# A change to a kernel

A Trainium2 kernel in raw Bass for eight cores. Each change is traced through the code before it is run; then its result is given, and at the end why.

## The inputs

From the reference program:

~~~python
kernel_name = 'mk_prb_d1_jaxref_1024_5ec320'
~~~

The reference program's inputs, by name, type and shape, before any split over the cores:

~~~text
L0_attn_x: float32 [4, 4096, 1024]
L0_attn_Wq: float32 [1024, 1024]
L0_attn_Wk: float32 [1024, 1024]
L0_attn_Wv: float32 [1024, 2048]
L0_attn_Wg: float32 [1024, 2048]
L0_attn_Wgk1: float32 [1024, 16]
L0_attn_Wgk2: float32 [16, 1024]
L0_attn_bgk2: float32 [1024]
L0_attn_Wo: float32 [2048, 1024]
L0_attn_rms_w: float32 [512]
L0_ffn_gate_W: float32 [1024, 4]
L0_ffn_gate_b: float32 [4]
L0_ffn_W1: float32 [4, 1024, 1024]
L0_ffn_b1: float32 [4, 1024]
L0_ffn_g1: float32 [4, 1024]
L0_ffn_be1: float32 [4, 1024]
L0_ffn_W2: float32 [4, 1024, 1024]
L0_ffn_b2: float32 [4, 1024]
L0_ffn_g2: float32 [4, 1024]
L0_ffn_be2: float32 [4, 1024]
~~~

## The kernel

This version passes the check below. Parts that the changes do not touch are left out, as marked.

~~~python
import contextlib
import numpy as np
import concourse.bass as bass
import concourse.mybir as mybir
from concourse.bass_utils import run_bass_kernel_spmd
F32 = mybir.dt.float32
BF16 = mybir.dt.bfloat16
I32 = mybir.dt.int32
ALU = mybir.AluOpType
ACT = mybir.ActivationFunctionType
AXL = mybir.AxisListType
D = 1024
# ... lines 13 to 16 left out
NE = 4
LR = 16
NDC = 8
# ... lines 20 to 31 left out
KB = 1024
NSLOT = 2 * NT + NE - 1
# ... lines 34 to 36 left out
class Table:
# ... lines 38 to 43 left out
        at = (self.body,) + key
        assert at not in self.new, at
        self.new[at] = value
    def get(self, key, default):
# ... lines 48 to 50 left out
        assert not self.old, f"nothing is known of {key}"
# ... lines 52 to 59 left out
    def up(self, *key, by=1):
        self.n += by
        if key:
            self.table.put((self.name,) + key, self.n)
        return self.h, by
    def here(self, *key):
        self.table.put((self.name,) + key, self.n)
    def at(self, *key):
        return self.h, self.table.get((self.name,) + key, 1)
    def last(self):
        return self.h, self.n
class Banks:
# ... lines 72 to 78 left out
    def take(self, *key):
        self.i += 1
        j = self.i % len(self.banks)
        before, self.held[j] = self.held[j], key
        self.table.put(("bank",) + key, self.banks[j])
        return self.banks[j], before
    def of(self, *key):
        return self.table.get(("bank",) + key, self.banks[0])
    def free(self, sem, *key):
        self.table.put(("freed",) + key, (sem.name, sem.n))
    def freed(self, key):
        name, n = self.table.get(("freed",) + key, ("pe_done", 1))
        return self.table.sems[name].h, n
# ... lines 92 to 96 left out
class Slots:
# ... lines 98 to 100 left out
        self.engine = engine
# ... lines 102 to 104 left out
    def load(self, key, ap, top):
        self.drop((key[0], key[1] - self.back) + key[2:])
        self.vals[key] = self.nc.values_load(
            ap, engines=(self.engine,), min_val=0, max_val=top,
            skip_runtime_bounds_check_because="computed from counts of at most 2304")
# ... lines 110 to 118 left out
    def drop_all(self):
        for key in list(self.vals):
            self.drop(key)
    def window(self, key, view, n, o=0):
        off = self.vals[key] + o
        cache = self.e.get_value_cache()
        made = self.made.setdefault(key, {})
        last = made.pop("address", None)
        if last is not None:
            self.e.free_register(cache.lookup(last).val)
        made[o] = ([off] if o else []) + [off * view.elem]
        made["address"] = off * view.elem + view.addr
        return view.ap[:, bass.ds(off, n)]
class Stages:
    def __init__(self, e):
# ... lines 134 to 139 stand in the diff
        if self.pairs:
            n = 2 * NT - self.pairs
            self.pairs -= 1
            self.scatter_pair(n)
    def skip(self, *a):
        pass
    begin = norms = load_wv = load_xp = p_T = p_gk = p_L1 = p_st = p_nm = p_scan = p_K = skip
    p_ET = p_mul = m_T = KT = OT = put = skip
    p_M = load_wv2 = load_wg = load_wq = odd_loads = m_load = m_st = m_nm = m_put = load_wv3 = skip
    odd_reset = s_W = after_state = f_put = f_T = f_loads = f_start = m_gk1 = m_route = skip
# ... lines 150 to 156 stand in the diff
        if n:
            E.p_nm(ORDER[n - 1])
    E.p_nm(ORDER[3])
    E.norms()
def walk_state(E):
    walk_norms(E)
    for n in range(4, 8):
        E.load_xp(n)
    for i in range(4):
        E.p_T(4, i)
    E.p_gk(4)
    for kc in range(4):
        E.p_L1(4, kc)
    E.p_scan(4, 0)
    for kc in range(4, NKC):
# ... lines 172 to 182 left out
    for i in range(4):
# ... lines 184 to 190 left out
        elif i == 1:
# ... lines 192 to 196 left out
        elif i == 2:
# ... lines 198 to 213 left out
    for b in (3, 2, 1, 0):
        n, m = b - 1, b - 2
        for i in range(PTILES[b]):
# ... lines 217 to 226 left out
            elif b and i < 3:
# ... lines 228 to 247 left out
            elif b == 0:
# ... lines 249 to 253 left out
            elif b == 0:
# ... lines 255 to 271 left out
    for kc in range(NKC):
# ... lines 273 to 275 left out
        elif kc == 3:
            E.m_gk1(1)
        elif kc == 5:
# ... lines 279 to 282 left out
        elif kc == 7:
# ... lines 284 to 311 left out
    for hf in range(TILES[u // 4] // 2):
        E.OT(u, hf)
    E.put(u)
def walk_G(E, b):
# ... lines 316 to 338 left out
    E.g_marked(b)
def side(E, b, h, j):
    t0 = BASE[b + 1] if b + 1 < NB else None
    if t0 is None:
# ... lines 343 to 346 left out
        elif h == 2 and j == 0:
            E.load_ogl(1)
        elif h == 2:
# ... lines 350 to 352 left out
    elif h < 2:
# ... lines 354 to 357 left out
    elif h == 2:
# ... lines 359 to 365 left out
def piece(E, b, h, j):
# ... lines 367 to 373 left out
    elif j < m:
# ... lines 375 to 435 left out
def walk_wo_start(E):
# ... lines 437 to 440 left out
    for g in range(6):
# ... lines 442 to 449 left out
        elif g == 2:
# ... lines 451 to 460 left out
    E.att_done()
def walk_wo(E, lo, hi):
    for q in range(lo, hi):
        if q == 6:
            E.load_ogl(4)
            E.load_vec(0)
        if q == 10:
            E.fit()
        E.wo_head(q)
        if q + 2 < NT:
            E.wo_load(q + 2)
        if 3 <= q < 7:
            E.load_e(0, 4 * q - 12, 4 * q - 8)
        elif 7 <= q < 11:
            E.load_e(1, 4 * q - 28, 4 * q - 24)
        elif 11 <= q < 14:
            E.load_e(2, (16 * (q - 11) + 2) // 3, (16 * (q - 10) + 2) // 3)
        for hf in range(2):
            E.wo_half(q, hf)
# ... lines 480 to 485 stand in the diff
    if own:
        E.z1(s)
    if th:
        E.th(s - 1)
    if s >= 3:
# ... lines 491 to 497 stand in the diff
    if s >= 3:
        E.y(s - 3)
    if s + 3 < n:
# ... lines 501 to 519 stand in the diff
def emit(table):
    nc = bass.Bass("TRN2", target_bir_lowering=False,
                   dynamic_dma_scratch_size=16384)
    dt = nc.dram_tensor
    def din(name, shape, dtype=F32):
        return dt(name, shape, dtype, kind="ExternalInput").ap()
    x_tm = din("x_tm", [T, D])
    xp_tm = din("xp_tm", [T, D])
    xf_tm = din("xf_tm", [512, D])
    flag = din("flag", [1, 1], I32)
    Wq = din("Wq", [D, DK])
    Wk = din("Wk", [D, DK])
    Wv = din("Wv", [D, DV])
    Wg = din("Wg", [D, DV])
    Wgk1 = din("Wgk1", [128, NDC * LR])
# ... lines 535 to 565 left out
    def at(name, shape, dtype, off):
        nbytes = int(np.prod(shape[1:])) * (2 if dtype == BF16 else 4)
        assert off + nbytes <= 212800, name
        return nc.alloc_sbuf_tensor_at(name, list(shape), dtype, offset=addr0 + off)
# ... lines 570 to 573 left out
    U = 96 * KB
# ... lines 575 to 619 left out
    r_oh = at("r_oh", [128, NSLOT], BF16, U + 98 * KB + 1536)
    e_off = [O_V, U, U + 32 * KB, O_G]
    s_we = [[view(f"s_we{l}_{dc}", [128, max(e_off) // 2 + D], BF16, l * 16 * KB + dc * 2 * KB)
# ... lines 623 to 625 left out
    s_b2 = at("s_b2", [128, D], BF16, U + 88 * KB)
# ... lines 627 to 632 left out
    s_hT = [at(f"s_hT{i}", [128, NDC, 128], BF16, U + (72 + 2 * i) * KB) for i in range(2)]
# ... lines 634 to 661 left out
    s_gbs = con("s_gbs", [128, 3, 2 * NDC], F32)
# ... lines 663 to 690 left out
    bank = [nc.alloc_psum_tensor(f"pb{i}", [128, 512], F32) for i in range(8)]
    bk = [b[:, :] for b in bank]
    bkh = [b[:, :].bitcast(BF16) for b in bank]
# ... lines 694 to 707 left out
    d_e, d_vec, d_li = sems("expert_in", NE), sems("vec_in", 3), sem("list_in")
# ... lines 709 to 716 left out
    rotZ, rotH = Banks([0, 1, 2, 3, 4, 5], table), Banks([6, 7], table)
# ... lines 718 to 756 left out
        E.flag1 = False
# ... lines 758 to 763 left out
        before = [j for j in range(b) if TILES[j] > i and (j or E.flag1)]
        return before[-1] if before else None
    class Tensor(Stages):
        def begin(self):
            self.flag = flag_of(mybir.EngineType.PE)
            self.slots = Slots(nc, self.e, mybir.EngineType.PE, 3)
        def p_T(self, b, i):
            e = self.e
            c = PBASE[b] + i
            bi, prev = rotT.take("T", b, i)
            if prev:
                e.wait_ge(*rotT.freed(prev))
# ... lines 776 to 778 left out
            for dc in range(NDC):
                t = e.transpose(out=bkh[bi][:, dc * 128:(dc + 1) * 128],
# ... lines 781 to 785 left out
        def p_gk(self, b):
            e = self.e
            N = PTILES[b] * 128
            bi, prev = rotT.take("p_gk", b)
            e.wait_ge(*rotT.freed(prev))
# ... lines 791 to 797 left out
        def p_L1(self, b, kc):
# ... lines 799 to 801 left out
            e.wait_ge(*rotT.freed(prev))
# ... lines 803 to 806 left out
        def p_ET(self, b, i):
            e = self.e
            bi, prev = rotE.take("ET", b, i)
            if prev:
                e.wait_ge(*rotE.freed(prev))
# ... lines 812 to 816 left out
        def p_K(self, b, i, j):
# ... lines 818 to 822 left out
            if prev:
                e.wait_ge(*rotK.freed(prev))
# ... lines 825 to 880 left out
        def f_T(self, tc):
            e = self.e
            bi, prev = rot.take("f_T", tc)
            if prev:
                e.wait_ge(*rot.freed(prev))
# ... lines 886 to 901 left out
        def m_T(self, tc):
            e = self.e
            bi, prev = rot.take("m_T", tc)
            if prev:
                e.wait_ge(*rot.freed(prev))
            e.wait_ge(*act.at("nrm_m", tc))
            for dc in range(NDC):
                t = e.transpose(out=bkh[bi][:, dc * 128:(dc + 1) * 128],
                                in_=s_xtm[tc % 2][:, dc * 128:(dc + 1) * 128], identity=c_id[:, :])
            t.then_inc(*pe.up("m_T", tc))
        def KT(self, u):
# ... lines 913 to 917 left out
            for k in range(2):
                for c in range(nt):
                    n = k * nt + c
                    t = e.transpose(out=bkh[3][:, n * 128:(n + 1) * 128],
# ... lines 922 to 924 left out
        def OT(self, u, hf):
            e = self.e
            bi, prev = rot.take("OT", u, hf)
            if prev:
                e.wait_ge(*rot.freed(prev))
            if hf == 0:
                e.wait_ge(*dve.at("ogs", u))
            for n in range(8):
                c, vc = 2 * hf + n // 4, n % 4
                t = e.transpose(out=bkh[bi][:, n * 128:(n + 1) * 128],
# ... lines 935 to 942 left out
        def m_gk1(self, b):
            e = self.e
            N = TILES[b] * 128
            bi, prev = rot.take("gk1", b)
            if prev:
                e.wait_ge(*rot.freed(prev))
# ... lines 949 to 956 left out
        def m_route(self, b):
            e = self.e
            nt = TILES[b]
            bi, prev = rot.take("route", b)
            if prev:
                e.wait_ge(*rot.freed(prev))
# ... lines 963 to 971 left out
        def gates(self, u):
# ... lines 973 to 975 left out
            for k in range(2):
                bi, prev = rot.take("gates", u, k)
                if prev:
                    e.wait_ge(*rot.freed(prev))
# ... lines 980 to 984 left out
        def G(self, b, h, i):
            e = self.e
            bi, prev = rot.take("G", b, h, i)
            if prev:
                e.wait_ge(*rot.freed(prev))
# ... lines 990 to 998 left out
        def g_marked(self, b):
            if b == NB - 1:
                pe.here("G all")
        def Q(self, u, k):
# ... lines 1003 to 1005 left out
            bi, prev = rot.take("Q", u, k)
            if prev:
                e.wait_ge(*rot.freed(prev))
# ... lines 1009 to 1015 left out
        def K(self, u, k):
# ... lines 1017 to 1019 left out
            bi, prev = rot.take("K", u, k)
            if prev:
                e.wait_ge(*rot.freed(prev))
# ... lines 1023 to 1029 left out
        def V(self, u, i):
            e = self.e
            b, h = u // 4, u % 4
            bi, prev = rot.take("V", u, i)
            if prev:
                e.wait_ge(*rot.freed(prev))
# ... lines 1036 to 1054 left out
        def C(self, u, c):
            e = self.e
            b, h, par = u // 4, u % 4, u % 2
            oi, prev = rotO.take("O", u, c)
            if prev:
                e.wait_ge(*rotO.freed(prev))
# ... lines 1061 to 1066 left out
            for k in range(2):
# ... lines 1068 to 1070 left out
                elif self.live(u - 4):
                    e.wait_ge(*dve.at("W", u - 4, TILES[b - 1] - 1, k))
                elif self.flag1:
# ... lines 1074 to 1077 left out
            for k in range(2):
                pi, prev = rotP.take("P", u, c, k)
                if prev:
                    e.wait_ge(*rotP.freed(prev))
                e.matmul(out=bk[pi], lhsT=s_kdT[par][:, k * TILES[b] + c, :], rhs=s_v[par][:, c, :],
                         start=True, stop=True).then_inc(*pe.up("P", u, c, k))
        def lists(self, j):
# ... lines 1085 to 1087 left out
            bi, prev = rot.take("lists")
            e.wait_ge(*rot.freed(prev))
# ... lines 1090 to 1096 left out
        def att_done(self):
            pe.here("att")
        def wo_head(self, q):
            e = self.e
            n, b, c = wo_tile(q)
            bi, prev = rot.take("head", q)
            e.wait_ge(*rot.freed(prev))
            e.matmul(out=bk[bi][:, 0:128], lhsT=s_wbx[:, NE * n:NE * n + 128], rhs=c_id[:, :],
                     start=True, stop=True).then_inc(*pe.up("head", q))
        def wo_half(self, q, dm):
# ... lines 1107 to 1109 left out
            bi, prev = rot.take("wo", q, dm)
            e.wait_ge(*rot.freed(prev))
# ... lines 1112 to 1124 left out
        def wo_done(self):
            pe.here("wo all")
            rotZ.held = [rot.held[0], rot.held[1], rot.held[2], None, None, None]
        def z1(self, s):
            e, slots = self.e, self.slots
            if s == 0:
                e.wait_ge(*dve.at("sl"))
            slots.load(("e", s), r_sl[0:1, 0, s:s + 1], NE - 1)
            self.load_w(s)
            for x, lo, hi in ((1, 0, 9), (2, 0, NT), (3, NT - BASE[1], NT + 7)):
                if lo <= s < hi:
                    with e.If(slots.vals[("e", s)] > x - 1):
                        e.wait_ge(d_e[x].h, E_ALL)
            for hf in range(2):
                bi, prev = rotZ.take("z1", s, hf)
                if prev:
                    e.wait_ge(*rotZ.freed(prev))
                if hf == 0:
                    if s == 0:
                        e.wait_ge(d_e[0].h, E_ALL)
                    for x, lo, hi in ((1, 0, 9), (2, 0, NT), (3, NT - BASE[1], NT + 7)):
                        if s == hi:
                            e.wait_ge(d_e[x].h, E_ALL)
                    e.wait_ge(*dve.at("xgT", s))
                for dc in range(NDC):
                    t = e.matmul(out=bk[bi], lhsT=s_xgT[s % 4][:, dc, :],
                                 rhs=slots.window(("w", s, hf), s_we[0][dc], 512),
                                 start=(dc == 0), stop=(dc == NDC - 1))
                t.then_inc(*pe.up("z1", s, hf))
        def load_w(self, s):
            for hf in range(2):
                self.slots.load(("w", s, hf), r_sl[0:1, 1 + hf, s:s + 1], max(e_off) // 2 + 512)
        def xpose(self, s):
            e = self.e
            bi, prev = rotH.take("xgT", s)
            if prev:
                e.wait_ge(*rotH.freed(prev))
            e.wait_ge(*d_g[s % 4].at(s))
            for dc in range(NDC):
                t = e.transpose(out=bkh[bi][:, dc * 128:(dc + 1) * 128],
                                in_=s_xg[s % 4][:, dc * 128:(dc + 1) * 128], identity=c_id[:, :])
            t.then_inc(*pe.up("xgT", s))
        def th(self, s):
            e = self.e
            bi, prev = rotH.take("th", s)
            if prev:
                e.wait_ge(*rotH.freed(prev))
            e.wait_ge(*act.at("zh", s))
            for dc in range(NDC):
# ... lines 1174 to 1196 stand in the diff
            if self.flag1:
                self.kept = [(list(r.held), r.i) for r in (rotZ, rotH)]
            else:
                for r, (was, i) in zip((rotZ, rotH), self.kept):
                    r.held, r.i = was, i
            for s in range(SB - 2, SB):
                self.load_w(s)
    class Scalar(Stages):
        def begin(self):
            self.flag = flag_of(mybir.EngineType.Activation)
        def rstd(self, mv, r, name, c):
            e = self.e
            e.wait_ge(*dve.at("aggr" + name, c))
            e.activation(out=r, in_=mv[:, 1:2], func=ACT.Ln,
                         bias=c_cv[:, 0:1]).then_inc(*act.up())
# ... lines 1212 to 1224 left out
        def p_T(self, b, i):
# ... lines 1226 to 1231 left out
            e.activation(out=p_xT[:, b % 2, :, i * 128:(i + 1) * 128],
                         in_=bkh[rotT.of("T", b, i)].rearrange("p (c n) -> p c n", n=128),
                         func=ACT.Identity).then_inc(*act.up("p_xT", b, i))
            rotT.free(act, "T", b, i)
        def p_L1(self, b, kc):
# ... lines 1237 to 1241 left out
            e.activation(out=p_L[:, par, kc, 0:N], in_=bk[rotT.of("p_L1", b, kc)][:, 0:N],
                         func=ACT.Exp, scale=-1.0,
                         bias=s_nbg[:, kc:kc + 1]).then_inc(*act.up("p_L1", b, kc))
            rotT.free(act, "p_L1", b, kc)
# ... lines 1246 to 1260 left out
        def p_ET(self, b, i):
# ... lines 1262 to 1268 left out
            e.activation(out=p_ET[0][:, :], in_=bkh[3],
                         func=ACT.Identity).then_inc(*act.up("ET", b, i))
            rotE.free(act, "ET", b, i)
        def p_M(self, p, tiles, first, last):
            e = self.e
            bank0, sums = SUMS[p]
            for x in sums[::2] if last else ():
# ... lines 1276 to 1279 left out
                rot.free(act, "MT", p, x)
        def s_W(self, kc):
# ... lines 1282 to 1285 left out
            rot.free(act, "s_W", kc)
        def f_T(self, tc):
# ... lines 1288 to 1291 left out
            e.activation(out=s_xnT[1][:, :, tc * 128:(tc + 1) * 128],
                         in_=bkh[rot.of("f_T", tc)].rearrange("p (c n) -> p c n", n=128),
                         func=ACT.Identity).then_inc(*act.up("f_xT", tc))
            rot.free(act, "f_T", tc)
# ... lines 1296 to 1300 left out
        def m_nm(self, tc):
# ... lines 1302 to 1307 left out
            elif not self.flag1:
# ... lines 1309 to 1312 left out
        def m_T(self, tc):
# ... lines 1314 to 1319 left out
            e.activation(out=s_xnT[(b + 1) % 2][:, :, i * 128:(i + 1) * 128],
                         in_=bkh[rot.of("m_T", tc)].rearrange("p (c n) -> p c n", n=128),
                         func=ACT.Identity).then_inc(*act.up("xnT", tc))
            rot.free(act, "m_T", tc)
        def OT(self, u, hf):
# ... lines 1325 to 1330 left out
            e.activation(out=s_ogT[u % 2][:, 2 * hf:2 * hf + 2, :, :]
                         .rearrange("p a b n -> p (a b n)"),
                         in_=bkh[rot.of("OT", u, hf)], func=ACT.Identity
                         ).then_inc(*act.up("OT", u, hf))
            rot.free(act, "OT", u, hf)
# ... lines 1336 to 1340 left out
        def gates(self, u):
# ... lines 1342 to 1346 left out
            for k in range(2):
                kc = 2 * h + k
                e.wait_ge(*pe.at("gates", u, k))
                e.activation(out=s_L[:, k, 0:N], in_=bk[rot.of("gates", u, k)][:, 0:N],
                             func=ACT.Exp, scale=-1.0,
                             bias=s_nbg[:, kc:kc + 1]).then_inc(*act.up("gates", u, k))
                rot.free(act, "gates", u, k)
# ... lines 1354 to 1374 left out
        def G(self, b, h, i):
# ... lines 1376 to 1380 left out
            e.activation(out=s_silu[:, i, h * HDV:(h + 1) * HDV], in_=bk[rot.of("G", b, h, i)],
                         func=ACT.Silu).then_inc(*act.up("G", b, h, i))
            rot.free(act, "G", b, h, i)
        def V(self, u, i):
# ... lines 1385 to 1391 left out
            e.activation(out=s_v[u % 2][:, i, :], in_=bk[rot.of("V", u, i)],
                         func=ACT.Identity).then_inc(*act.up("V", u, i))
            rot.free(act, "V", u, i)
        def C(self, u, c):
# ... lines 1396 to 1403 left out
            e.activation(out=s_sq[:, :], in_=bk[rotO.of("O", u, c)], func=ACT.Square,
# ... lines 1405 to 1415 left out
        def att_done(self):
            act.here("att")
        def wo_load(self, q):
# ... lines 1419 to 1422 left out
            elif q >= 4:
# ... lines 1424 to 1433 left out
        def load_e(self, x, lo, hi):
# ... lines 1435 to 1437 left out
            elif x < 3:
# ... lines 1439 to 1443 left out
            elif lo == 0:
# ... lines 1445 to 1447 left out
            for i in range(lo, hi):
                l, dc = i // NDC, i % NDC
                row = (2 * x + l) * D + dc * 128
                e.dma_start(out=s_we[l][dc].ap[:, e_off[x] // 2:e_off[x] // 2 + D],
# ... lines 1452 to 1456 left out
        def r1(self, s):
            self.rstd(s_mvf[:, s % 2, :], s_rf[:, s % 2, 0:1], "1", s)
        def zh(self, s):
            e = self.e
            p = s % 2
            e.wait_ge(*dve.at("nb1", s))
            if s >= 2:
                e.wait_ge(*pe.at("th", s - 2))
            elif s == 0:
                e.wait_ge(*pe.at("wo all"))
            e.activation(out=s_zh[p][:, :], in_=s_z1[p][:, :], func=ACT.Identity,
                         scale=s_rf[:, p, 0:1],
                         bias=s_rf[:, p, 1:2]).then_inc(*act.up("zh", s))
        def relu(self, s, lo, hi):
            e = self.e
            p, bi = s % 2, rotH.of("th", s)
            if lo == 0:
                e.wait_ge(*pe.at("th", s))
                e.wait_ge(*dve.at("gb", s))
                if s >= 2:
                    e.wait_ge(*pe.at("z2", s - 2, 1))
            for dc in range(lo, hi):
                t = e.activation(out=s_hT[p][:, dc, :], in_=bkh[bi][:, dc * 128:(dc + 1) * 128],
                                 func=ACT.Relu, scale=s_gbs[:, s % 3, dc:dc + 1],
                                 bias=s_gbs[:, s % 3, NDC + dc:NDC + dc + 1])
            if hi == NDC:
                t.then_inc(*act.up("hT", s))
                rotH.free(act, "th", s)
        def stats2(self, s):
            self.rstd(s_mvf[:, 2 + s % 2, :], s_rf[:, 2 + s % 2, 0:1], "2", s)
        def norm2(self, s):
            e = self.e
            p = s % 2
            e.wait_ge(*dve.at("nb2", s))
            if s >= 2:
                e.wait_ge(*dve.at("y", s - 2))
            for hf in range(2):
                e.activation(out=s_z2[p][:, hf * 512:(hf + 1) * 512], in_=bk[rotZ.of("z2", s, hf)],
                             func=ACT.Identity, scale=s_rf[:, 2 + p, 0:1],
                             bias=s_rf[:, 2 + p, 1:2]).then_inc(*act.up("n2", s, hf))
                rotZ.free(act, "z2", s, hf)
    class Vector(Stages):
        def begin(self):
# ... lines 1500 to 1503 left out
            self.slots = Slots(nc, e, mybir.EngineType.DVE, 4)
# ... lines 1505 to 1514 left out
        def nbias(self, mv, r, out, name, c):
            self.e.scalar_tensor_tensor(out=out, in0=mv[:, 0:1], scalar=-1.0, in1=r, op0=ALU.mult,
                                        op1=ALU.mult).then_inc(*dve.up(name, c))
# ... lines 1518 to 1525 left out
        def norms(self):
            e = self.e
            e.wait_ge(d_c0.h, C0)
            e.tensor_scalar(out=s_nbg[:, :], in0=s_bgk[:, :], scalar1=-1.0, scalar2=None,
                            op0=ALU.mult).then_inc(*dve.up("nbg"))
        def p_T(self, b, i):
# ... lines 1532 to 1537 left out
            e.tensor_copy(out=p_xT[:, b % 2, :, i * 128:(i + 1) * 128],
                          in_=bkh[rotT.of("T", b, i)].rearrange("p (c n) -> p c n", n=128)
                          ).then_inc(*dve.up("p_xT", b, i))
            rotT.free(dve, "T", b, i)
        def p_gk(self, b):
# ... lines 1543 to 1545 left out
            e.tensor_copy(out=p_gk1[:, 0:N],
                          in_=bk[rotT.of("p_gk", b)][:, 0:N]).then_inc(*dve.up("p_gk1", b))
            rotT.free(dve, "p_gk", b)
        def p_scan(self, b, q):
# ... lines 1550 to 1552 left out
            for kc in range(q * 2, q * 2 + 2):
                e.tensor_tensor_scan(out=p_L[:, par, kc, 0:N],
                                     data0=c_one5[:, :].broadcast_to([128, N]),
                                     data1=p_L[:, par, kc, 0:N], initial=0.0, op0=ALU.mult,
                                     op1=ALU.add).then_inc(*dve.up())
# ... lines 1558 to 1562 left out
            else:
                e.tensor_tensor(out=car, in0=car, in1=last, op=ALU.add).then_inc(*dve.up())
# ... lines 1565 to 1567 left out
            e.tensor_scalar(out=s_nb[:, par, q * 2:q * 2 + 2], in0=car, scalar1=-1.0 / GN,
                            scalar2=None, op0=ALU.mult).then_inc(*dve.up("p_nb", b, q))
        def p_mul(self, b, i, j):
# ... lines 1571 to 1573 left out
            e.tensor_tensor(
                out=p_kdT(PBASE[b] + i)[:, j * 512:(j + 1) * 512], in0=bk[rotK.of("p_K", b, i, j)],
                in1=p_ET[i % 2][:, j * 512:(j + 1) * 512],
                op=ALU.mult).then_inc(*dve.up("p_kd", b, i, j))
            rotK.free(dve, "p_K", b, i, j)
        def p_ET(self, b, i):
# ... lines 1580 to 1586 left out
            e.tensor_copy(out=p_ET[1][:, :], in_=bkh[3]).then_inc(*dve.up("ET", b, i))
            rotE.free(dve, "ET", b, i)
        def p_M(self, p, tiles, first, last):
            e = self.e
            bank0, sums = SUMS[p]
            for x in sums[1::2] if last else ():
# ... lines 1593 to 1595 left out
                rot.free(dve, "MT", p, x)
# ... lines 1597 to 1601 left out
        def f_T(self, tc):
# ... lines 1603 to 1606 left out
            e.tensor_copy(out=s_xnT[1][:, :, tc * 128:(tc + 1) * 128],
                          in_=bkh[rot.of("f_T", tc)].rearrange("p (c n) -> p c n", n=128)
                          ).then_inc(*dve.up("f_xT", tc))
            rot.free(dve, "f_T", tc)
        def f_start(self):
# ... lines 1612 to 1616 left out
            e.tensor_scalar(out=s_rs[:, 2, 0:4], in0=s_rsp[:, 0, c:c + 4], scalar1=1.0,
                            scalar2=None, op0=ALU.add).then_inc(*dve.up())
# ... lines 1619 to 1627 left out
        def m_nm(self, tc):
# ... lines 1629 to 1631 left out
            e.tensor_scalar(out=s_rs[:, 2, tc:tc + 1], in0=s_rs[:, 0, tc:tc + 1], scalar1=1.0,
                            scalar2=None, op0=ALU.add).then_inc(*dve.up())
        def m_gk1(self, b):
# ... lines 1635 to 1637 left out
            e.tensor_copy(out=s_gk1[b % 2][:, 0:N],
                          in_=bk[rot.of("gk1", b)][:, 0:N]).then_inc(*dve.up("gk1", b))
            rot.free(dve, "gk1", b)
        def m_route(self, b):
# ... lines 1642 to 1646 left out
            e.tensor_tensor(
                out=g, in0=bk[rot.of("route", b)][:, 0:4 * nt].rearrange("p (a b) -> p a b", b=4),
                in1=s_gateb[:, :].unsqueeze(1).broadcast_to([128, nt, 4]),
                op=ALU.add).then_inc(*dve.up())
            rot.free(dve, "route", b)
            e.wait_ge(*dve.last())
            for x in range(NE):
                if x > 0:
                    e.tensor_tensor(out=s_win[:, 0:nt, x, 0:x], in0=g[:, :, 0:x],
                                    in1=g[:, :, x:x + 1].broadcast_to([128, nt, x]),
                                    op=ALU.is_ge).then_inc(*dve.up())
                if x < NE - 1:
                    e.tensor_tensor(out=s_win[:, 0:nt, x, x + 1:NE], in0=g[:, :, x + 1:NE],
                                    in1=g[:, :, x:x + 1].broadcast_to([128, nt, NE - 1 - x]),
                                    op=ALU.is_gt).then_inc(*dve.up())
            e.wait_ge(*dve.last())
            e.tensor_reduce(out=s_rk[:, 0:nt, :], in_=s_win[:, 0:nt, :, :], axis=AXL.X,
                            op=ALU.add).then_inc(*dve.up())
# ... lines 1665 to 1672 left out
            e.tensor_tensor(out=g, in0=g,
                            in1=s_m1[:, 0, 0:nt].unsqueeze(2).broadcast_to([128, nt, 4]),
                            op=ALU.subtract).then_inc(*dve.up("less top", b))
            e.wait_ge(*act.at("route", b))
            e.tensor_tensor(out=g, in0=g, in1=s_sel[:, own, :], op=ALU.mult).then_inc(*dve.up())
            e.wait_ge(*dve.last())
            e.tensor_reduce(out=s_m1[:, 1, 0:nt], in_=g, axis=AXL.X,
                            op=ALU.add).then_inc(*dve.up())
# ... lines 1681 to 1683 left out
            e.tensor_tensor(out=s_w[:, own, :], in0=g,
                            in1=s_m1[:, 1, 0:nt].unsqueeze(2).broadcast_to([128, nt, 4]),
                            op=ALU.mult).then_inc(*dve.up())
            e.wait_ge(*dve.last())
            e.tensor_copy(out=s_wb[:, own, :], in_=s_w[:, own, :]).then_inc(*dve.up("route", b))
        def scan(self, u, k):
# ... lines 1690 to 1694 left out
            e.tensor_tensor_scan(out=s_L[:, k, 0:N], data0=c_rst[:, 0:N],
                                 data1=s_L[:, k, 0:N], initial=0.0, op0=ALU.mult,
                                 op1=ALU.add).then_inc(*dve.up("scan", u, k))
        def Q(self, u, k):
# ... lines 1699 to 1705 left out
            e.tensor_tensor(out=s_qg[u % 2][:, k, 0:N], in0=bk[rot.of("Q", u, k)][:, 0:N],
                            in1=s_Eq[:, k, 0:N], op=ALU.mult).then_inc(*dve.up("Q", u, k))
            rot.free(dve, "Q", u, k)
        def K(self, u, k):
# ... lines 1710 to 1716 left out
            e.tensor_tensor(out=s_kd[u % 2][:, k, 0:N], in0=bk[rot.of("K", u, k)][:, 0:N],
                            in1=s_Em[:, k, 0:N], op=ALU.mult).then_inc(*dve.up("K", u, k))
            rot.free(dve, "K", u, k)
        def KT(self, u):
# ... lines 1721 to 1725 left out
            e.tensor_copy(out=s_kdT[par][:, 0:2 * nt, :].rearrange("p a n -> p (a n)"),
                          in_=bkh[3][:, 0:2 * nt * 128]).then_inc(*dve.up("kdT", u))
        def A(self, u):
# ... lines 1729 to 1734 left out
            e.tensor_tensor(
                out=s_AT[:, 0:nt, :],
                in0=bk[3][:, 0:nt * 128].rearrange("p (c n) -> p c n", n=128),
                in1=c_mask[:, :].unsqueeze(1).broadcast_to([128, nt, 128]),
                op=ALU.mult).then_inc(*dve.up("AT", u))
# ... lines 1740 to 1742 left out
            e.tensor_tensor(
                out=q4, in0=q4,
                in1=s_eb[:, 2 * h:2 * h + 2, BASE[b]:BASE[b] + nt].unsqueeze(3)
                .broadcast_to([128, 2, nt, 128]), op=ALU.mult).then_inc(*dve.up("qi", u))
        def C(self, u, c):
            e = self.e
            b, h, par = u // 4, u % 4, u % 2
            for k in range(2):
# ... lines 1751 to 1754 left out
                elif self.live(u - 4):
                    e.wait_ge(*dve.at("W", u - 4, TILES[b - 1] - 1, k))
                elif self.flag1:
                    e.wait_ge(*dve.at("W zero"))
                e.scalar_tensor_tensor(
                    out=s_W[:, kc, :], in0=s_W[:, kc, :],
                    scalar=s_eb[:, kc, BASE[b] + c:BASE[b] + c + 1],
                    in1=bk[rotP.of("P", u, c, k)], op0=ALU.mult,
                    op1=ALU.add).then_inc(*dve.up("W", u, c, k))
                rotP.free(dve, "P", u, c, k)
# ... lines 1765 to 1767 left out
            e.tensor_tensor(out=s_og[par][:, c, :], in0=bk[rotO.of("O", u, c)],
                            in1=s_silu[:, c, h * HDV:(h + 1) * HDV],
                            op=ALU.mult).then_inc(*dve.up("og", u, c))
            rotO.free(dve, "O", u, c)
        def out(self, u):
# ... lines 1773 to 1776 left out
            for c in range(nt):
                t = e.tensor_scalar(out=s_og[par][:, c, :], in0=s_og[par][:, c, :],
                                    scalar1=s_ssq[:, par, 1, c:c + 1], scalar2=None, op0=ALU.mult)
            t.then_inc(*dve.up("ogs", u))
        def OT(self, u, hf):
# ... lines 1782 to 1787 left out
            e.tensor_copy(out=s_ogT[u % 2][:, 0:2, :, :].rearrange("p a b n -> p (a b n)"),
                          in_=bkh[rot.of("OT", u, hf)]).then_inc(*dve.up("OT", u, hf))
            rot.free(dve, "OT", u, hf)
        def att_done(self):
# ... lines 1792 to 1794 left out
        def lists0(self):
# ... lines 1796 to 1800 left out
            ps = bk[rot.of("lists")]
# ... lines 1802 to 1805 left out
            rot.free(dve, "lists")
            e.wait_ge(*dve.last())
            for x in range(NE):
                t = e.tensor_tensor_scan(out=r_f[:, :, x],
                                         data0=c_one5[:, :].broadcast_to([128, NT]),
                                         data1=tot[:, :, x], initial=0.0, op0=ALU.mult,
                                         op1=ALU.add)
            t.then_inc(*dve.up("run"))
        def lists1(self):
            e = self.e
            e.wait_ge(*dve.at("run"))
            e.tensor_scalar(out=r_t[:, 0, :], in0=r_f[:, NT - 1, :], scalar1=127.0, scalar2=None,
                            op0=ALU.add).then_inc(*dve.up("full"))
# ... lines 1819 to 1826 left out
            e.tensor_tensor_scan(out=r_t[:, 2, :], data0=c_one5[:, :].broadcast_to([128, NE]),
                                 data1=r_t[:, 1, :], initial=0.0, op0=ALU.mult,
                                 op1=ALU.add).then_inc(*dve.up())
# ... lines 1830 to 1836 left out
            for x in range(1, NE):
# ... lines 1838 to 1842 left out
                if x == 1:
                    e.tensor_copy(out=r_sf[:, 0, :], in_=r_sf[:, 2, :])
                    e.tensor_scalar(out=r_sf[:, 1, :], in0=r_sf[:, 2, :], scalar1=step,
                                    scalar2=float(e_off[0] // 2), op0=ALU.mult,
                                    op1=ALU.add).then_inc(*dve.up())
                else:
                    e.tensor_tensor(out=r_sf[:, 0, :], in0=r_sf[:, 0, :], in1=r_sf[:, 2, :],
                                    op=ALU.add)
                    e.scalar_tensor_tensor(out=r_sf[:, 1, :], in0=r_sf[:, 2, :], scalar=step,
                                           in1=r_sf[:, 1, :], op0=ALU.mult,
                                           op1=ALU.add).then_inc(*dve.up())
        def lists2(self):
# ... lines 1855 to 1857 left out
            e.tensor_scalar(out=r_oh[:, :], in0=r_sf[:, 0, :], scalar1=c_cv[:, 3:4], scalar2=None,
                            op0=ALU.is_equal)
            e.tensor_scalar(out=r_sl[:, 2, :], in0=r_sf[:, 1, :], scalar1=512.0, scalar2=None,
                            op0=ALU.add)
            e.tensor_scalar(out=r_sl[:, 3, :], in0=r_sf[:, 0, :], scalar1=float(D), scalar2=None,
                            op0=ALU.mult)
            e.tensor_scalar(out=r_sl[:, 4, :], in0=r_sf[:, 0, :], scalar1=float(2 * NDC),
                            scalar2=None, op0=ALU.mult).then_inc(*dve.up("sl"))
        def lists3(self):
# ... lines 1867 to 1875 left out
            e.tensor_tensor(out=r_f[:, :, :], in0=r_f[:, :, :],
                            in1=own.rearrange("p (a b) -> p a b", b=4),
                            op=ALU.add).then_inc(*dve.up())
# ... lines 1879 to 1890 left out
            e.tensor_tensor(out=r_f[:, :, :], in0=r_f[:, :, :], in1=tot,
                            op=ALU.add).then_inc(*dve.up())
            e.wait_ge(*dve.last())
            e.tensor_tensor(out=r_f[:, :, :], in0=r_f[:, :, :],
                            in1=r_t[:, 3, :].unsqueeze(1).broadcast_to([128, NT, NE]), op=ALU.add)
# ... lines 1896 to 1901 left out
        def picked(self, k, is_k):
# ... lines 1903 to 1905 left out
            e.tensor_tensor(out=tot, in0=is_k[:, :, :], in1=r_f[:, :, :],
                            op=ALU.mult).then_inc(*dve.up())
            e.wait_ge(*dve.last())
            e.tensor_reduce(out=s_rsp[:, k, :], in_=tot, axis=AXL.X, op=ALU.add).then_inc(*dve.up())
            e.wait_ge(*dve.last())
            e.tensor_tensor(out=r_row[:, k, :], in0=s_rsp[:, k, :], in1=c_dump[:, k, :],
                            op=ALU.add).then_inc(*dve.up())
            e.wait_ge(*dve.last())
            e.tensor_tensor(out=tot, in0=is_k[:, :, :], in1=s_w[:, :, :],
                            op=ALU.mult).then_inc(*dve.up())
            e.wait_ge(*dve.last())
            e.tensor_reduce(out=r_pair[:, k, :, 1].bitcast(F32), in_=tot, axis=AXL.X,
                            op=ALU.add).then_inc(*dve.up())
            e.wait_ge(*dve.last())
            e.tensor_copy(out=r_pair[:, k, :, 0], in_=c_tok[:, :]).then_inc(*dve.up("pairs", k))
        def scale_wo(self, q):
            e = self.e
            e.wait_ge(d_wo[q].h, 16)
            for vc in range(4):
                t = e.tensor_scalar(out=s_wo[:, 4 * q + vc, :], in0=s_wo[:, 4 * q + vc, :],
                                    scalar1=s_rms[:, vc:vc + 1], scalar2=None, op0=ALU.mult)
            t.then_inc(*dve.up("wo", q))
        def wo_head(self, q):
# ... lines 1929 to 1932 left out
            e.tensor_copy(out=s_wT[:, q % 2, :],
                          in_=bk[rot.of("head", q)][:, 0:128]).then_inc(*dve.up("wT", q))
            rot.free(dve, "head", q)
        def wo_half(self, q, dm):
# ... lines 1937 to 1941 left out
            e.tensor_tensor(out=xs, in0=xs, in1=bk[rot.of("wo", q, dm)],
                            op=ALU.add).then_inc(*dve.up("wo out", q, dm))
            rot.free(dve, "wo", q, dm)
        def wo_done(self):
            dve.here("wo all")
        def load_v(self, s):
            self.slots.load(("v", s), r_sl[0:1, 3, s:s + 1], (NE - 1) * D)
        def z1(self, s):
            e, slots = self.e, self.slots
            if s == 0:
                e.wait_ge(*dve.at("sl"))
            self.load_v(s)
            slots.load(("g", s), r_sl[0:1, 4, s:s + 1], (NE - 1) * 2 * NDC)
            if s >= 3:
                e.wait_ge(*act.at("hT", s - 3))
            e.tensor_copy(out=s_gbs[:, s % 3, :],
                          in_=slots.window(("g", s), v_gb, 2 * NDC)).then_inc(*dve.up("gb", s))
            if s == 0:
                e.wait_ge(*pe.at("wo all"))
                e.wait_ge(*act.at("wo all"))
                e.wait_ge(*d_vec[0].at("b1"))
                for d in d_ob + d_xr:
                    e.wait_ge(*d.at("all"))
            if s >= 2:
                e.wait_ge(*act.at("zh", s - 2))
            for hf in range(2):
                e.wait_ge(*pe.at("z1", s, hf))
                e.tensor_tensor(out=s_z1[s % 2][:, hf * 512:(hf + 1) * 512],
                                in0=bk[rotZ.of("z1", s, hf)],
                                in1=slots.window(("v", s), s_b1, 512, hf * 512),
                                op=ALU.add).then_inc(*dve.up("z1", s, hf))
                rotZ.free(dve, "z1", s, hf)
        def xpose(self, s):
            e = self.e
            e.wait_ge(*pe.at("xgT", s))
            if s >= 4:
                e.wait_ge(*pe.at("z1", s - 4, 1))
            elif s == 0:
                e.wait_ge(*pe.at("wo", NT - BASE[1] - 1, 1))
            e.tensor_copy(out=s_xgT[s % 4][:, :, :].rearrange("p a n -> p (a n)"),
                          in_=bkh[rotH.of("xgT", s)]).then_inc(*dve.up("xgT", s))
            rotH.free(dve, "xgT", s)
        def stats1(self, s):
            zt = s_z1[s % 2]
# ... lines 1986 to 1991 stand in the diff
            self.nbias(s_mvf[:, p, :], s_rf[:, p, 0:1], s_rf[:, p, 1:2], "nb1", s)
        def stats2(self, s):
            e = self.e
            bn = s_bnf[:, 2 + s % 2, :]
            e.wait_ge(*pe.at("z2", s, 0))
            e.bn_stats(out=bn[:, 0:6], in_=bk[rotZ.of("z2", s, 0)])
            e.wait_ge(*pe.at("z2", s, 1))
            e.bn_stats(out=bn[:, 6:12], in_=bk[rotZ.of("z2", s, 1)]).then_inc(*dve.up())
            e.wait_ge(*dve.last())
            e.bn_aggr(out=s_mvf[:, 2 + s % 2, :], in_=bn).then_inc(*dve.up("aggr2", s))
        def norm2(self, s):
            e = self.e
            p = 2 + s % 2
            e.wait_ge(*act.at("rstd2", s))
            e.tensor_tensor(out=s_rf[:, p, 0:1], in0=s_rf[:, p, 0:1],
                            in1=s_list[:, s, 1:2].bitcast(F32), op=ALU.mult).then_inc(*dve.up())
            e.wait_ge(*dve.last())
            self.nbias(s_mvf[:, p, :], s_rf[:, p, 0:1], s_rf[:, p, 1:2], "nb2", s)
        def y(self, s):
            e = self.e
            p = s % 2
            if s == 0:
                e.wait_ge(*d_vec[2].at("g2"))
            e.wait_ge(*act.at("n2", s, 1))
            if s >= 2:
                e.wait_ge(*d_y.at(s - 2))
            e.tensor_tensor(out=s_y[p][:, :], in0=s_z2[p][:, :],
                            in1=self.slots.window(("v", s), s_g2, D),
                            op=ALU.mult).then_inc(*dve.up("y", s))
        def fresh(self):
            self.slots.drop_all()
        def slots_again(self):
            for s in range(SB - 3, SB):
                self.load_v(s)
    class Pool(Stages):
# ... lines 2027 to 2161 left out
        def load_vec(self, i):
# ... lines 2163 to 2174 left out
            for x in range(NE):
                e.dma_start(out=dst.ap[:, x * D:(x + 1) * D],
                            in_=src[x, :, :]).then_inc(*d_vec[i].up(by=16))
            d_vec[i].here(("b1", None, "g2")[i])
        def load_b2(self):
            e = self.e
            self.wait_att()
            e.dma_start(out=s_b2[:, :], in_=b2p).then_inc(*d_vec[1].up(by=16))
            d_vec[1].here("b2")
# ... lines 2184 to 2201 left out
        def y(self, s):
            e = self.e
            e.wait_ge(*dve.at("y", s))
            if s:
                e.wait_ge(*d_y.last())
            else:
                for d in d_ob:
                    e.wait_ge(*d.at("all"))
            e.indirect_dma_start(
                out=out_d, out_offset=bass.IndirectOffsetOnAxis(ap=s_list[:, s, 0:1], axis=0),
                in_=s_y[s % 2][:, :], in_offset=None,
                compute_op=ALU.add).then_inc(*d_y.up(s, by=16))
        def done(self):
# ... lines 2215 to 2218 left out
    class Sync(Stages):
# ... lines 2220 to 2293 left out
        def fit(self):
# ... lines 2295 to 2307 left out
        def done(self):
# ... lines 2309 to 2371 left out
def make_inputs(core, inp):
# ... lines 2373 to 2397 left out
    slots = np.broadcast_to(np.arange(NSLOT, dtype=np.float32)[None, :], (128, NSLOT))
# ... lines 2399 to 2443 left out
~~~

## The check

Each version is built for the chip and then run in the instruction-level simulator with its race detector on. The run must end, and the outputs must be finite and agree with the reference within bounds. A version can fail by a data race, a semaphore race, a deadlock, NaN or inf, wrong values, a read of memory that it has not written, or a refusal by the build. The simulator fills memory that was never written with NaN and refuses most reads of bytes that still belong to an earlier tile. The race detector takes semaphore waits and drains, with what follows from them, as order. Queue order serves between TensorE's matmuls and transposes, except in the row-tile case below; on another engine it does not order a compute instruction's write after an earlier compute instruction's read, whatever the distance. It also counts as data races, when nothing orders them, two engines on one PSUM bank and 32-partition quadrant, reads included; two matmuls from different row tiles of one tiling mode into one bank and quadrant; and two Pool instructions in which different Q7 cores both read or both write the same 16 partitions, the cores being counted from each operand's start partition. A wait on an engine's compute instruction covers its earlier compute instructions. Most reads of SBUF or PSUM bytes last written under another tensor's name are refused, padding included.

## Change 1, to the kernel above

~~~diff
--- before.py
+++ after.py
@@ -134,6 +134,7 @@
         self.e = e
         self.flag1 = False
         self.pairs = 0
+        self.last2 = ()
     def live(self, u):
         return u >= H or (self.flag1 and u >= 0)
     def scatter(self):
@@ -150,7 +151,7 @@
     gates = scan = gates_b = G = Q = K = V = A = C = end = out = lists = scatter_pair = load_wo = scale_wo = skip
     cast = load_ogl = wo_load = wo_head = wo_half = load_vec = load_e = load_b2 = be2 = skip
     joined = zero_rows = gather = xpose = wo_done = z1 = norm2 = stats1 = relu = th = skip
-    r1 = y = nb1 = zh = z2 = stats2 = done = slots_again = att_done = fit = g_marked = fresh = skip
+    relu_v = r1 = y = nb1 = zh = z2 = stats2 = done = slots_again = att_done = fit = g_marked = fresh = skip
 def walk_norms(E):
     for n in range(4):
         E.p_st(ORDER[n])
@@ -480,6 +481,19 @@
             E.scatter()
             E.scatter()
 def walk_step(E, s, n):
+    if s >= n - 1:
+        if s == n - 1:
+            walk_last(E, s)
+        elif s == n:
+            walk_behind(E, n)
+        else:
+            E.norm2(s - 3)
+            E.y(s - 3)
+            if s == n + 1:
+                E.z2(s - 2, 0)
+                E.z2(s - 2, 1)
+                E.stats2(s - 2)
+        return
     own, th = s < n, 1 <= s <= n
     if s + 6 < n:
         E.gather(s + 6)
@@ -491,7 +505,7 @@
         E.norm2(s - 3)
     if own:
         E.stats1(s)
-    if th and s != n - 1:
+    if th:
         E.relu(s - 1, 0, 4)
     if own:
         E.r1(s)
@@ -501,19 +515,40 @@
         E.xpose(s + 3)
     if own:
         E.nb1(s)
-    if th and s != n - 1:
+    if th:
         E.relu(s - 1, 4, NDC)
     if own:
         E.zh(s)
-    if th and s == n - 1:
-        E.relu(s - 1, 0, NDC)
-    if 2 <= s < n + 2:
-        E.z2(s - 2)
+    if s >= 2:
+        E.z2(s - 2, 0)
+        E.z2(s - 2, 1)
         E.stats2(s - 2)
     if s < 4:
         E.load_e(3, 4 * s, 4 * s + 4)
+def walk_last(E, s):
+    E.z1(s)
+    E.th(s - 1)
+    E.norm2(s - 3)
+    E.stats1(s)
+    E.r1(s)
+    E.relu_v(s - 1)
+    E.nb1(s)
+    E.y(s - 3)
+    E.zh(s)
+    E.z2(s - 2, 0)
+    E.z2(s - 2, 1)
+    E.stats2(s - 2)
+def walk_behind(E, n):
+    E.z2(n - 2, 0)
+    E.th(n - 1)
+    E.z2(n - 2, 1)
+    E.relu_v(n - 1)
+    E.norm2(n - 3)
+    E.y(n - 3)
+    E.stats2(n - 2)
 def walk_rest(E, n):
     E.slots_again()
+    E.last2 = (n - 2, n - 1)
     for s in range(SB, n + 3):
         walk_step(E, s, n)
     E.done()
@@ -1174,23 +1209,22 @@
                 t = e.transpose(out=bkh[bi][:, dc * 128:(dc + 1) * 128],
                                 in_=s_zh[s % 2][:, dc * 128:(dc + 1) * 128], identity=c_id[:, :])
             t.then_inc(*pe.up("th", s))
-        def z2(self, s):
+        def z2(self, s, hf):
             e, slots = self.e, self.slots
-            for hf in range(2):
-                bi, prev = rotZ.take("z2", s, hf)
-                if prev:
-                    e.wait_ge(*rotZ.freed(prev))
-                if hf == 0:
-                    e.wait_ge(*act.at("hT", s))
-                for dc in range(NDC):
-                    e.matmul(out=bk[bi], lhsT=s_hT[s % 2][:, dc, :],
-                             rhs=slots.window(("w", s, hf), s_we[1][dc], 512), start=(dc == 0),
-                             stop=False)
-                if s == 0 and hf == 0:
-                    e.wait_ge(*d_vec[1].at("b2"))
-                e.matmul(out=bk[bi], lhsT=r_oh[:, s:s + 1].broadcast_to([128, 128]),
-                         rhs=s_b2[:, hf * 512:(hf + 1) * 512], start=False,
-                         stop=True).then_inc(*pe.up("z2", s, hf))
+            bi, prev = rotZ.take("z2", s, hf)
+            if prev:
+                e.wait_ge(*rotZ.freed(prev))
+            if hf == 0:
+                e.wait_ge(*(dve if s in self.last2 else act).at("hT", s))
+            for dc in range(NDC):
+                e.matmul(out=bk[bi], lhsT=s_hT[s % 2][:, dc, :],
+                         rhs=slots.window(("w", s, hf), s_we[1][dc], 512), start=(dc == 0),
+                         stop=False)
+            if s == 0 and hf == 0:
+                e.wait_ge(*d_vec[1].at("b2"))
+            e.matmul(out=bk[bi], lhsT=r_oh[:, s:s + 1].broadcast_to([128, 128]),
+                     rhs=s_b2[:, hf * 512:(hf + 1) * 512], start=False,
+                     stop=True).then_inc(*pe.up("z2", s, hf))
         def fresh(self):
             self.slots.drop_all()
         def slots_again(self):
@@ -1986,6 +2020,22 @@
             self.e.wait_ge(*dve.at("z1", s, 1))
             self.stats((zt[:, 0:512], zt[:, 512:1024]), s_bnf[:, s % 2, :], s_mvf[:, s % 2, :], "1",
                        s)
+        def relu_v(self, s):
+            e = self.e
+            p, bi = s % 2, rotH.of("th", s)
+            e.wait_ge(*pe.at("th", s))
+            e.wait_ge(*dve.at("gb", s))
+            e.wait_ge(*pe.at("z2", s - 2, 1))
+            for dc in range(NDC):
+                t = e.tensor_scalar(out=s_hT[p][:, dc, :], in0=bkh[bi][:, dc * 128:(dc + 1) * 128],
+                                    scalar1=s_gbs[:, s % 3, dc:dc + 1],
+                                    scalar2=s_gbs[:, s % 3, NDC + dc:NDC + dc + 1], op0=ALU.mult,
+                                    op1=ALU.add)
+            t.then_inc(*dve.up())
+            e.wait_ge(*dve.last())
+            e.tensor_scalar(out=s_hT[p][:, :, :], in0=s_hT[p][:, :, :], scalar1=0.0, scalar2=None,
+                            op0=ALU.max).then_inc(*dve.up("hT", s))
+            rotH.free(dve, "th", s)
         def nb1(self, s):
             p = s % 2
             self.e.wait_ge(*act.at("rstd1", s))
~~~

### Trace

1. The hunks, in order.
 - `Stages.__init__`: adds `self.last2 = ()`.
 - Skip list: gains `relu_v`.
 - `walk_step`: sends s = n-1, n, n+1 and n+2 to a new branch, with new orders for n-1 and n.
 - Main path: relu loses its `s != n - 1` tests, and z2 is called per half.
 - `walk_last`, `walk_behind`: new. `walk_rest` sets `E.last2 = (n - 2, n - 1)`.
 - Tensor `z2(s, hf)`: one half per call, and the hT wait picks dve or act.
 - Vector `relu_v`: new. It touches s_hT, s_gbs, a rotH bank and dve keys.

2. Names and calls. Other engines inherit `relu_v` as `skip(self, *a)`. `last2` is set per engine object before the loop of each `walk_rest`, so a second body replaces it. The main path runs only for s < n-1, so there `own` is true and `s < n + 2` holds without a test. The removed calls `gather(s + 6)` and `xpose(s + 3)` were already off for s >= n-1, and `load_e` needs s < 4. The callers of `walk_step` for s < SB are left out, so the n they pass cannot be read.

3. Is every stage emitted exactly once?
 - At s = n-2 the main path gives z1(n-2), th(n-3), norm2(n-5), relu(n-3), y(n-5), z2(n-4).
 - `walk_last` gives z1(n-1), th(n-2), norm2(n-4), relu_v(n-2), y(n-4), zh(n-1), z2(n-3), stats2(n-3).
 - `walk_behind` gives z2(n-2), th(n-1), relu_v(n-1), norm2(n-3), y(n-3), stats2(n-2).
 - s = n+1 gives norm2(n-2), y(n-2), z2(n-1), stats2(n-1). s = n+2 gives norm2(n-1), y(n-1).
 Nothing is missing or doubled, so the assertion `at not in self.new` has no repeated "hT" or "th" free to catch.

4. Could a wait still ask for an Activation "hT" that is no longer made? The last two now come from dve. `z1(s)` waits `act.at("hT", s - 3)`, at most n-4, which Scalar still makes. `z2` chooses dve for n-2 and n-1, and act for n-3. No other printed line reads that key.

5. PSUM rotation on rotZ, six banks. The takes before `walk_behind` run z2(n-4,0), z2(n-4,1), z1(n-1,0), z1(n-1,1), z2(n-3,0), z2(n-3,1). So z2(n-2,0) takes the bank of z2(n-4,0), freed by Scalar norm2(n-4) in `walk_last`, and z2(n-2,1) takes its neighbour. z2(n-1,0) and z2(n-1,1) get the banks of z1(n-1), freed by Vector z1. Inside `walk_last`, z1(n-1) takes those of z2(n-5), freed at s = n-2, and z2(n-3) takes those of z1(n-2). Each take carries `e.wait_ge(*rotZ.freed(prev))`.

6. rotH, two banks. xpose has ended by then, so th(n-1) follows th(n-2) and th(n-3). It reuses th(n-3)'s bank, freed by Scalar relu(n-3). th(n-2) lies in the other bank, so Vector reading it does not meet the transposes of th(n-1). The Trainium skill's PSUM page makes same-bank, same-quadrant access by two engines an error; these are different banks, and each read waits `pe.at("th", s)`.

7. Is there a cycle in `walk_last`? Vector runs z1, norm2(n-4), stats1, relu_v(n-2), nb1(n-1), y(n-4), stats2(n-3). relu_v(n-2) needs th(n-2), which needs zh(n-2) from the step before, plus z2(n-4,1), also from before. nb1(n-1) needs r1(n-1), for which Scalar first runs norm2(n-4); that needs Vector's nb2(n-4), earlier in the list. zh(n-1) follows nb1. TensorE's z2(n-3) needs act hT(n-3), already made. Every edge points backwards.

8. Then `walk_behind`. TensorE: z2(n-2,0) needs relu_v(n-2); th(n-1) needs zh(n-1); z2(n-2,1) follows. Vector: relu_v(n-1) needs th(n-1) and z2(n-3,1); norm2(n-3) needs Scalar stats2(n-3), the last of Scalar's `walk_last`. Scalar norm2(n-3) needs nb2(n-3) and y(n-5). Vector stats2(n-2) comes last, needing z2(n-2,1). At s = n+1, norm2(n-2) needs rstd2(n-2), issued before it on Scalar. The waits unwind.

9. Does relu_v race on s_hT? Slot (n-2)%2 was written by Scalar relu(n-4) and read by z2(n-4). `e.wait_ge(*pe.at("z2", s - 2, 1))` covers both, since z2(n-4) waited for act hT(n-4). The eight multiplies share one increment on the last, and `e.wait_ge(*dve.last())` precedes the in-place max. The Trainium skill's Vector page says the DRAIN after each op does not make a same-engine read after write safe and that a semaphore does; this wait supplies it. The max increments dve "hT", and TensorE waits for that. In `walk_behind`, slot (n-1)%2 waits z2(n-3,1) likewise.

10. s_gbs. The copy for s increments "gb" on Vector, and relu_v waits for it. With three slots, n-3, n-2 and n-1 occupy different ones, and the last write, at z1(n-1), replaces n-4 after act hT(n-4). No later write meets the new reads.

11. Statistics buffers with the changed order. stats2(n-2) reuses parity n-4. y(n-4) in `walk_last` waited n2(n-4,1), which waited nb2(n-4), so the old reads of mvf and s_rf are finished before bn_aggr and rstd write. stats2(n-3) stands behind y(n-5), and stats2(n-1) behind y(n-3). For bn, norm2's wait on rstd2 covers the earlier bn_aggr. Moving nb1 ahead of y does not touch these slots.

12. Registers. Tensor keeps three steps (`Slots(..., 3)`): z1(n-1) loads w(n-1) and drops w(n-4), whose z2 is already issued. w(n-3) to w(n-1) stay. Vector keeps four: v(n-5) is dropped at z1(n-1), after y(n-5). Splitting z2 keeps each half's own `("w", s, hf)` key.

13. Operands and values of relu_v. The input is bf16 in PSUM, which VectorE may read at element alignment. The scalars are two fp32 [P,1] columns of one dtype; the output is bf16 in SBUF. The second operation has a single SBUF input. Rounding to bf16 before max with 0 gives the same as after. `scale*x + bias` then ReLU equals the old ACTIVATE to rounding. z2 still starts at dc = 0 and stops at the b2 matmul; th(n-1) between halves writes another bank.

14. Weighing. No printed line shows a fault. The riskiest new access is Vector's write of s_hT in place of Scalar, closed by `e.wait_ge(*pe.at("z2", s - 2, 1))` and by the dve choice in z2. What remains is in left-out lines: the callers' n, and any hidden user of act "hT". The forecast is a pass.

Verdict before the run: it passes the check (chance of passing: 88 in 100).

### Result

The version passed the check. It also gave the right result on a Trainium2 chip.

## Why change 1 passed

A near version failed with a data race:

~~~text
PsumBankConflict: PSUM bank conflict (core 0): DVE READ(pb6) and the earlier Activation READ(pb6) both use PSUM bank 6, partitions 0-31, and nothing orders them: the earlier instruction is Activation instruction #1123 and engine DVE is only synchronized with Activation instructions through #1119.
Prior Instruction I-3224 : ACT Activation out=[dt.bfloat16@s_hT1_135_set+384:[[1024, 128], [1, 128]]] in=[dt.bfloat16@pb6_set+384:[[1024, 128], [1, 128]], dt.float32@s_gbs_158_set+27:[[48, 128], [1, 1]], dt.float32@s_gbs_158_set+19:[[48, 128], [1, 1]], 0] func=ActivationFunctionType.Relu  update:S[act_done]++1
[cut]
~~~

From that version to this one:

~~~diff
--- before.py
+++ after.py
@@ -135,5 +135,5 @@
         self.flag1 = False
         self.pairs = 0
-        self.halved = ()
+        self.last2 = ()
     def live(self, u):
         return u >= H or (self.flag1 and u >= 0)
@@ -529,5 +529,4 @@
     E.z1(s)
     E.th(s - 1)
-    E.relu(s - 1, 0, 4)
     E.norm2(s - 3)
     E.stats1(s)
@@ -544,5 +543,4 @@
     E.th(n - 1)
     E.z2(n - 2, 1)
-    E.relu(n - 1, 0, 4)
     E.relu_v(n - 1)
     E.norm2(n - 3)
@@ -551,5 +549,5 @@
 def walk_rest(E, n):
     E.slots_again()
-    E.halved = (n - 2, n - 1)
+    E.last2 = (n - 2, n - 1)
     for s in range(SB, n + 3):
         walk_step(E, s, n)
@@ -1218,7 +1216,5 @@
                 e.wait_ge(*rotZ.freed(prev))
             if hf == 0:
-                e.wait_ge(*act.at("hT", s))
-                if s in self.halved:
-                    e.wait_ge(*dve.at("hT", s))
+                e.wait_ge(*(dve if s in self.last2 else act).at("hT", s))
             for dc in range(NDC):
                 e.matmul(out=bk[bi], lhsT=s_hT[s % 2][:, dc, :],
@@ -1518,5 +1514,5 @@
                                  func=ACT.Relu, scale=s_gbs[:, s % 3, dc:dc + 1],
                                  bias=s_gbs[:, s % 3, NDC + dc:NDC + dc + 1])
-            if hi == NDC or s in self.halved:
+            if hi == NDC:
                 t.then_inc(*act.up("hT", s))
                 rotH.free(act, "th", s)
@@ -2031,5 +2027,5 @@
             e.wait_ge(*dve.at("gb", s))
             e.wait_ge(*pe.at("z2", s - 2, 1))
-            for dc in range(4, NDC):
+            for dc in range(NDC):
                 t = e.tensor_scalar(out=s_hT[p][:, dc, :], in0=bkh[bi][:, dc * 128:(dc + 1) * 128],
                                     scalar1=s_gbs[:, s % 3, dc:dc + 1],
@@ -2038,7 +2034,7 @@
             t.then_inc(*dve.up())
             e.wait_ge(*dve.last())
-            half = s_hT[p][:, 4:NDC, :]
-            e.tensor_scalar(out=half, in0=half, scalar1=0.0, scalar2=None,
+            e.tensor_scalar(out=s_hT[p][:, :, :], in0=s_hT[p][:, :, :], scalar1=0.0, scalar2=None,
                             op0=ALU.max).then_inc(*dve.up("hT", s))
+            rotH.free(dve, "th", s)
         def nb1(self, s):
             p = s % 2
~~~

The near version broke on the PSUM bank that `th` fills: two engines read it there. Scalar's `E.relu(s - 1, 0, 4)` or `E.relu(n - 1, 0, 4)` took the first four blocks, and Vector's `for dc in range(4, NDC)` took the rest. Before its reads of the bank `relu_v` waits only on pe "th", dve "gb" and pe "z2", so nothing held Vector behind Scalar.

The message names both sides as reads of `pb6`. The printed activation reads column 384, which is dc 3, Scalar's last block, and writes `s_hT1`. Disjoint columns do not help: the checker counts two engines on one bank and quadrant, reads included, and the Trainium skill's PSUM page states the same for reads against reads.

Here both `relu` calls are gone from the tail and `for dc in range(NDC):` lets Vector alone read the bank. `rotH.free(dve, "th", s)` names that reader, and `(dve if s in self.last2 else act).at("hT", s)` makes z2 wait for it. Scalar's last `relu(n-3)` reads the other rotH bank, the one `th(n-1)` takes again only after `rotH.freed(prev)`. The version also ran correctly on the chip.

The trace in hindsight. The forecast was right. Steps 3 and 6 decided it: step 3 lists only `relu_v` for n-2 and n-1, and step 6 places th(n-2) and th(n-1) in alternate rotH banks. Step 6 tested Vector against the transposes and did not spell out Scalar's `relu` as a second reader. Steps 2 and 14 left open the n passed by unprinted callers and a hidden user of act "hT"; the pass settles both for the checked run. Step 12 leaned partly on the unprinted body of the slot drop.

To carry over. When elementwise work on one PSUM tile moves or is split between ScalarE and VectorE, check that no two engines read the same bank and quadrant without a wait, even at disjoint columns, and that the bank's free and the consumer's wait name the engine that now reads it.
